# A change to a kernel

A Trainium2 kernel in Tile. Each change is traced through the code before it is run; then its result is given, and at the end why.

## The inputs

From the reference program:

~~~python
kernel_name = 'mk_gnn_resnorm_d4_gnn_r16_839b92'
~~~

The reference program's inputs, by name, type and shape:

~~~text
x: float32 [6250, 256]
src: int32 [106250]
dst: int32 [106250]
edge_weight: float32 [106250]
L0_gnn_w_self: float32 [256, 256]
L0_gnn_w_neigh: float32 [256, 256]
L1_gnn_W1: float32 [3, 256, 256]
L1_gnn_b1: float32 [3, 256]
L1_gnn_W2: float32 [3, 256, 256]
L1_gnn_b2: float32 [3, 256]
L1_gnn_eps: float32 [3]
L1_gnn_gamma: float32 [3, 256]
L1_gnn_beta: float32 [3, 256]
L2_gnn_W_gc: float32 [256, 256]
L2_gnn_b_gc: float32 [256]
L2_gnn_W_res: float32 [256, 256]
L2_gnn_b_res: float32 [256]
L2_gnn_Wg: float32 [256, 64]
L2_gnn_bg: float32 [64]
L2_gnn_w1: float32 [64, 256, 512]
L2_gnn_b1: float32 [64, 512]
L2_gnn_w2: float32 [64, 512, 256]
L2_gnn_b2: float32 [64, 256]
L2_gnn_gamma: float32 [256]
L2_gnn_beta: float32 [256]
L3_gnn_weight: float32 [256, 256]
L3_gnn_learnable_diag: float32 [256]
L3_gnn_bias: float32 [256]
~~~

## The kernel

This version passes the check below. Parts that the changes do not touch are left out, as marked.

~~~python
from contextlib import ExitStack
import concourse.bass as bass
import concourse.tile as tile
from concourse import mybir
from concourse._compat import with_exitstack
F32 = mybir.dt.float32
F16 = mybir.dt.float16
BF = mybir.dt.bfloat16
U8 = mybir.dt.uint8
I32 = mybir.dt.int32
U32 = mybir.dt.uint32
AF = mybir.ActivationFunctionType
OP = mybir.AluOpType
PSUM = bass.MemoryType.PSUM
DRAM = bass.MemoryType.DRAM
N = 6250
NT = 49
NP = NT * 128
LAST = N - (NT - 1) * 128
E = 106250
EP = 125
EC = E // EP
CT = 19
W = CT * 128
NET = (E + 127) // 128
D = 256
H = 512
NX = 64
CAP = 1024
# ... lines 30 to 36 left out
SPARSE3 = [b for b in range(NT) if b not in DENSE3]
NG = (NT + 5) // 6
HW = NG * 64
RUN = 80
WS = W + RUN
TBL = NT * WS
RR = NT + 2
SORT_STEPS = 10
AHEAD = 9
EVERY = 13
SORT_RATE = (11, 11, 13, 14)
SIZES = (512, 256, 128, 64)
SURE = (9, 13, 12, 40)
THREE = ((0, 0), (0, 1), (1, 0))
WN = 2 * H + 4 * D
WDVE = 512
MOST = (32, 64, 64, 64)
STEP = (4, 5, 6, 6)
EPS = 1e-5
LO = 2048.0
SLOTS = NX * CAP
DUMP = SLOTS
DUMPB = SLOTS + 2 * NP
class Banks:
    def __init__(self, pool, same=None, **bufs):
        self.pool, self.same, self.bufs = pool, same or {}, bufs
    def tile(self, shape, dt, name):
        name = self.same.get(name, name)
        return self.pool.tile(shape, dt, name=name, bufs=self.bufs.get(name, 1))
@with_exitstack
def tile_gnn(ctx: ExitStack, tc: tile.TileContext, x, xT, src, dst, ew,
# ... lines 68 to 72 left out
    def dram(name, shape, dt):
        if name in dbg:
            return dbg[name]
        pool = ctx.enter_context(tc.tile_pool(name="d_" + name, bufs=1, space=DRAM))
# ... lines 77 to 83 left out
    LG = dram("LG", [NP, NX], F32)
    X3 = dram("X3", [NP, D], F32)
    DG = dram("DG", [NP, 2], F32)
    TS = [dram(f"TS{i}", [NP, 2 * D], F16) for i in range(4)]
    ADJ = dram("ADJ", [ND, 128, NT * 128], F16)
    AGG = dram("AGG", [NP + 128, D], F32)
    REC = dram("REC", [DUMPB + 512, 2], I32)
# ... lines 91 to 93 left out
    SP = [mybir.EngineType.SP]
    cp = ctx.enter_context(tc.tile_pool(name="consts", bufs=1))
# ... lines 96 to 103 left out
    iofi = cp.tile([128, 128], I32, name="iofi")
    nc.gpsimd.iota(iofi, pattern=[[1, 128]], base=0, channel_multiplier=0)
    iopi = cp.tile([128, 2], I32, name="iopi")
    nc.gpsimd.iota(iopi, pattern=[[128, 2]], base=0, channel_multiplier=1)
    iof = cp.tile([128, 128], F32, name="iof")
    nc.vector.tensor_copy(iof, iofi)
    iof16 = cp.tile([128, 128], F16, name="iof16")
    nc.gpsimd.iota(iof16, pattern=[[1, 128]], base=0, channel_multiplier=0, allow_small_or_imprecise_dtypes=True)
    iop = cp.tile([128, 2], F32, name="iop")
    nc.vector.tensor_copy(iop, iopi)
    ones = cp.tile([128, 128], F32, name="ones")
    nc.vector.memset(ones, 1.0)
    ones16 = cp.tile([128, 128], F16, name="ones16")
    nc.vector.memset(ones16, 1.0)
    ident = cp.tile([128, 128], F32, name="ident")
    nc.vector.tensor_scalar(ident, iof, iop[:, 0:1], None, op0=OP.is_equal)
    below16 = cp.tile([128, 128], F16, name="below16")
    nc.vector.tensor_scalar(below16, iof, iop[:, 0:1], None, op0=OP.is_gt)
# ... lines 122 to 124 left out
    nc.vector.tensor_scalar(rowm, iop[:, 0:1], float(LAST), None, op0=OP.is_lt)
    onesl = cp.tile([128, 128], F32, name="onesl")
    nc.vector.tensor_scalar(onesl, ones, rowm, None, op0=OP.mult)
    edges = cp.tile([128, NT, CT], I32, name="edges")
    dloc = cp.tile([128, NT, CT], F32, name="dloc")
    prow_i = cp.tile([1, 64], I32, name="prow_i")
    bad_i = cp.tile([1, 1], I32, name="bad_i")
# ... lines 132 to 136 left out
    acc = [cp.tile([128, NX], F16, name=f"acc{i}") for i in range(2)]
    bad2_i = cp.tile([1, 1], I32, name="bad2_i")
# ... lines 139 to 141 left out
    hix = cp.tile([128, NT, CT], F16, name="hix")
    zero16 = cp.tile([128, 2 * NT], F16, name="zero16")
    nc.vector.memset(zero16, 0.0)
    recv = cp.tile([128, 2, 2], I32, name="recv")
# ... lines 146 to 148 left out
    xa = ctx.enter_context(tc.tile_pool(name="xa", bufs=1))
    P["xs"] = [[xa.tile([128, 2 * D], F16, name=f"xa{a}") for a in range(NT)], None]
    sctx = ExitStack()
    gps = sctx.enter_context(tc.tile_pool(name="gps", bufs=1, space=PSUM))
    sop = sctx.enter_context(tc.tile_pool(name="sop", bufs=2))
    with tc.tile_pool(name="prep", bufs=1) as pp, tc.tile_pool(name="prep_ps", bufs=1, space=PSUM) as pps:
        di = pp.tile([EP, EC + 1], I32, name="di")
# ... lines 156 to 159 left out
        nc.vector.tensor_scalar(tile0, iof[:, :64], 128.0, None, op0=OP.mult)
        has = pp.tile([EP, 64], F32, name="has")
        nc.vector.tensor_scalar(has, tile0[:EP], df[:, 0:1], None, op0=OP.is_gt)
        nxt = pp.tile([EP, 64], F32, name="nxt")
        nc.vector.tensor_scalar(nxt, tile0[:EP], df[:, EC:EC + 1], None, op0=OP.is_gt)
        nc.vector.tensor_tensor(has, has, nxt, OP.subtract)
        cnt = pp.tile([64, 4], F32, name="cnt")
        nc.vector.memset(cnt, 0.0)
        t128 = pp.tile([64, 1], F32, name="t128")
        nc.vector.tensor_scalar(t128, iop[:64, 0:1], 128.0, None, op0=OP.mult)
        for h in range(2):
# ... lines 171 to 174 left out
            nc.vector.tensor_scalar(jn[:, :z - a], sel[:, :z - a], t128, None, op0=OP.is_lt, op1=OP.add,
                                    accum_out=cnt[:, h:h + 1])
        wh = pp.tile([EP, 2], F32, name="wh")
        nc.vector.tensor_scalar(wh[:, 0:1], iop[:EP, 0:1], float(EC), None, op0=OP.mult)
        nc.vector.memset(wh[:, 1:2], 1.0)
        whp = pps.tile([64, 2], F32, name="whp")
        nc.tensor.matmul(whp, has, wh, start=True, stop=True)
        nc.vector.tensor_tensor(cnt[:, 2:3], cnt[:, 0:1], cnt[:, 1:2], OP.add)
        nc.vector.tensor_tensor(cnt[:, 2:3], cnt[:, 2:3], whp[:, 1:2], OP.mult)
        nc.vector.tensor_tensor(cnt[:, 2:3], cnt[:, 2:3], whp[:, 0:1], OP.add)
        nc.vector.tensor_scalar(cnt[:, 2:3], cnt[:, 2:3], float(E), 0.0, op0=OP.min, op1=OP.max)
        prp = pps.tile([1, 64], F32, name="prp")
        nc.tensor.transpose(prp, cnt[:, 2:3], ident[:64, :64])
# ... lines 188 to 191 left out
        nc.vector.tensor_tensor(junk, df[:, :EC], df[:, 1:], OP.is_gt)
        nc.vector.reduce_sum(flags[:EP, 0:1], junk, mybir.AxisListType.X)
        wide = pp.tile([1, NT], F32, name="wide")
        nc.vector.memset(prow[:, NT:NT + 1], float(E))
        nc.vector.tensor_tensor(wide, prow[:, 1:NT + 1], prow[:, :NT], OP.subtract)
        nc.vector.tensor_scalar(wide, wide, float(W), None, op0=OP.is_gt)
        nc.vector.reduce_sum(flags[0:1, 1:2], wide, mybir.AxisListType.X)
    def tile_edges(b):
        v = nc.values_load(prow_i[0:1, b:b + 1], engines=SP, min_val=0, max_val=E,
                           skip_runtime_bounds_check_because="a count of edges")
        dl = cp.tile([128, CT], I32, name="dl", bufs=4)
        for t, a in ((edges[:, b, :], src), (dl, dst), (wgt[:, b, :], ew)):
            nc.sync.dma_start(t, a[bass.ds(v, W)].rearrange("(p c) -> p c", c=CT))
        nc.vector.tensor_scalar(dloc[:, b, :], dl, float(128 * b), None, op0=OP.subtract)
    def tile_sources(pool, b):
        hi = pool.tile([128, 7, CT], I32, name="hi", bufs=2)
# ... lines 208 to 210 left out
        nc.vector.tensor_scalar(no, dloc[:, b:b + 7, :], 127.5, 1000.0, op0=OP.is_gt, op1=OP.mult)
# ... lines 212 to 218 left out
    def init_tables(pool):
        rp = pool.tile([128, SLOTS // 128, 2], I32, name="rp", bufs=1)
# ... lines 221 to 223 left out
        rq = pool.tile([128, 4, 2], I32, name="rq")
        nc.gpsimd.memset(rq, 0)
        nc.gpsimd.iota(rq[:, :, 1], pattern=[[0, 4]], base=2 * NP, channel_multiplier=1)
        nc.sync.dma_start(REC[DUMPB:, :].rearrange("(p j) w -> p j w", p=128), rq)
        nc.vector.memset(acc[0], 0.0)
# ... lines 229 to 244 left out
    def one_hot(pool, v, w, name, bufs, dt=F16, io=None):
# ... lines 246 to 250 left out
    def one_hot_act(pool, v, name, bufs):
        n = v.shape[1]
        t = pool.tile([128, n, 128], F16, name=name, bufs=bufs)
# ... lines 254 to 257 left out
    def init_runs():
        m = sop.tile([128, 2 * RR], F32, name="ru_m", bufs=1)
        f = sop.tile([128, 2 * RR], F32, name="ru_f", bufs=1)
        for h in range(2):
            o = h * RR
            nc.vector.tensor_scalar(f[:, o:o + NT - 1], iof[:, :NT - 1], 1.0, None, op0=OP.add)
# ... lines 264 to 266 left out
        nc.vector.tensor_scalar(P["pass"], f, iop[:, 0:1], None, op0=OP.is_equal)
        ex = sop.tile([128, 1], F32, name="ru_e", bufs=1)
        nc.vector.tensor_scalar(ex, iop[:, 0:1], NT - 0.5, None, op0=OP.is_gt)
# ... lines 270 to 274 left out
        nc.vector.tensor_scalar(half, iop[:, 0:1], RR - 0.5, None, op0=OP.is_gt)
        row = sop.tile([128, 1], F32, name="ru_r", bufs=1)
        nc.vector.scalar_tensor_tensor(row, half, float(-RR), iop[:, 0:1], op0=OP.mult, op1=OP.add)
        P["step"] = sop.tile([128, 2], F32, name="ru_c", bufs=1)
        nc.vector.tensor_scalar(P["step"][:, 1:2], half, float(TBL), None, op0=OP.mult)
        nc.vector.tensor_scalar(m[:, 0:1], row, NT - 0.5, float(RUN), op0=OP.is_gt, op1=OP.mult)
        nc.vector.tensor_tensor(P["step"][:, 0:1], P["step"][:, 1:2], m[:, 0:1], OP.add)
        nc.vector.tensor_scalar(m[:, 0:1], row, NT + 0.5, float(RUN), op0=OP.is_gt, op1=OP.mult)
        nc.vector.tensor_tensor(P["step"][:, 0:1], P["step"][:, 0:1], m[:, 0:1], OP.add)
        P["dump"] = sop.tile([128, 1], F32, name="ru_d", bufs=1)
        nc.vector.tensor_scalar(P["dump"], iop[:, 0:1], float(RUN), float(2 * TBL), op0=OP.mult, op1=OP.add)
        at = sop.tile([128, 2], F32, name="at", bufs=2)
        nc.vector.tensor_scalar(m[:, 0:1], row, NT - 0.5, None, op0=OP.is_lt)
        nc.vector.tensor_tensor(m[:, 0:1], m[:, 0:1], row, OP.mult)
        nc.vector.scalar_tensor_tensor(at[:, 0:1], m[:, 0:1], float(WS), P["step"][:, 0:1], op0=OP.mult, op1=OP.add)
        nc.vector.scalar_tensor_tensor(at[:, 1:2], m[:, 0:1], float(WS), P["step"][:, 1:2], op0=OP.mult, op1=OP.add)
        nc.vector.tensor_scalar(at[:, 1:2], at[:, 1:2], float(W), None, op0=OP.add)
        P["at"] = at
        P["left"] = sop.tile([128, CT, CT], F16, name="ru_l", bufs=1)
        nc.vector.tensor_tensor(P["left"], iof16[:, :CT, None].to_broadcast([128, CT, CT]),
                                iof16[:, None, :CT].to_broadcast([128, CT, CT]), OP.is_gt)
    def sort_stream():
# ... lines 297 to 303 left out
        def ranks3(b):
            h = hix[:, b, :]
            eq = sop.tile([128, CT, CT], F16, name="eq", bufs=1)
# ... lines 307 to 311 left out
            jk = sop.tile([128, CT, NT], F16, name="sj", bufs=1)
            nc.vector.tensor_tensor(jk, S["ha"], S["pre"][:, None, :].to_broadcast([128, CT, NT]), OP.mult)
            rk = sop.tile([128, CT], F32, name="rk", bufs=1)
            nc.vector.reduce_sum(rk, jk, mybir.AxisListType.X)
            nc.vector.tensor_tensor(rk, rk, own, OP.add)
            S["rk"] = rk
        def places(b):
# ... lines 319 to 321 left out
            nc.vector.tensor_scalar(rot, hix[:, b, :], float(b), None, op0=OP.subtract)
            nc.vector.tensor_scalar(neg, rot, 0.0, float(NT), op0=OP.is_lt, op1=OP.mult)
            nc.vector.tensor_tensor(rot, rot, neg, OP.add)
            nc.vector.tensor_scalar(m, rk, RUN - 0.5, None, op0=OP.is_gt)
            nc.vector.tensor_scalar(half, rk, 2 * RUN - 0.5, None, op0=OP.is_gt)
            nc.vector.tensor_tensor(half, half, m, OP.add)
            nc.vector.scalar_tensor_tensor(jp, half, float(-RUN), rk, op0=OP.mult, op1=OP.add)
            nc.vector.scalar_tensor_tensor(sp, m, float(NT - 1), half, op0=OP.mult, op1=OP.add)
            nc.vector.tensor_tensor(sp, sp, rot, OP.add)
            nc.vector.tensor_scalar(neg, rot, 0.5, None, op0=OP.is_gt)
            nc.vector.tensor_tensor(neg, neg, m, OP.mult)
            nc.vector.scalar_tensor_tensor(neg, rk, 3 * RUN - 0.5, neg, op0=OP.is_gt, op1=OP.add)
# ... lines 334 to 336 left out
            nc.vector.tensor_scalar(v1, v1, float(16384 * b + 1), None, op0=OP.add)
            S["sp"], S["jp"], S["v1"] = sp, jp, v1
        def hots(b, a, z):
# ... lines 340 to 344 left out
            S["jm"] = one_hot(sop, S["jp"][:, a:z], RUN, "jm", 1, F32, iof)
# ... lines 346 to 359 left out
        def out1(b):
# ... lines 361 to 363 left out
            cnt = sop.tile([RR, 2], F32, name="cnt", bufs=2)
            jk = sop.tile([RR, RUN], F32, name="cj", bufs=1)
            nc.vector.tensor_scalar(jk, run[:RR], 0.0, None, op0=OP.is_gt, op1=OP.add, accum_out=cnt[:, 1:2])
            u = sop.tile([RR, 2], F32, name="u", bufs=2)
            nc.vector.tensor_scalar(u, at[:RR], P["main"][:RR], None, op0=OP.mult)
            nc.vector.tensor_tensor(u[:, 0:1], u[:, 0:1], cnt[:, 1:2], OP.add)
            ok = sop.tile([128, 2], F32, name="ok2", bufs=2)
            n = 2 * RR
            nc.vector.tensor_tensor(ok[:n, 0:1], at[:n, 0:1], at[:n, 1:2], OP.is_le)
            nc.vector.tensor_tensor(ok[:n, 1:2], at[:n, 0:1], P["dump"][:n], OP.subtract)
            nc.vector.tensor_tensor(ok[:n, 1:2], ok[:n, 1:2], ok[:n, 0:1], OP.mult)
            nc.vector.tensor_tensor(ok[:n, 1:2], ok[:n, 1:2], P["dump"][:n], OP.add)
            ix = sop.tile([128, 1], I32, name="rix", bufs=3)
# ... lines 377 to 384 left out
            at = sop.tile([128, 2], F32, name="at", bufs=2)
            nc.vector.tensor_tensor(at[:n], st, P["step"][:n], OP.add)
            P["at"] = at
        def out3(b):
            pt = gps.tile([RUN, 2 * RR], F32, name="pre")
            nc.tensor.transpose(pt, S["rs"], ident[:2 * RR, :2 * RR])
            rt = sop.tile([RUN, 2 * RR], F32, name="rt", bufs=1)
            nc.scalar.activation(rt, pt, AF.Copy)
# ... lines 393 to 408 left out
        bb = sop.tile([1, 2], F32, name="bb", bufs=1)
# ... lines 410 to 420 left out
    def degree_stream(ps):
# ... lines 422 to 440 left out
        tot = ps.tile([128, NT], F32, name="g1")
        nc.tensor.matmul(tot, ones, deg[:, 0, :], start=True, stop=True)
        ov = sop.tile([128, NT], F32, name="ov", bufs=1)
        nc.vector.tensor_scalar(ov, tot, float(W), None, op0=OP.is_gt)
        nc.vector.reduce_sum(flags[:, 2:3], ov, mybir.AxisListType.X)
        fp = ps.tile([1, 6], F32, name="g1")
# ... lines 447 to 453 left out
    def transposed(wk, ps, rows, name):
        pt = ps.tile([128, 2, 128], F32, name="pt")
# ... lines 456 to 460 left out
    def product(ps, pairs, n=D, name="g2"):
# ... lines 462 to 504 left out
        at = transposed(wk, ps, a, "at")
# ... lines 506 to 509 left out
        nc.scalar.activation(sq, p, AF.Square, accum_out=ss)
# ... lines 511 to 543 left out
            p1 = ps.tile([128, 2, 128], F32, name="g1")
# ... lines 545 to 558 left out
            nc.vector.scalar_tensor_tensor(u, u, r, P["be", l], op0=OP.mult, op1=OP.add)
# ... lines 560 to 580 left out
    def stage2(wk, ps, o, agg, x2):
# ... lines 582 to 590 left out
        mt = transposed(wk, ps, m, "at")
# ... lines 592 to 609 left out
    def route(wk, ps, b, lg):
# ... lines 611 to 622 left out
        pre = ps.tile([128, NX], F32, name="g1")
# ... lines 624 to 626 left out
        jk = wk.tile([128, NX], F32, name="jk")
        for k in range(2):
            nc.vector.scalar_tensor_tensor(jk, iof[:, :NX], ef[:, k:k + 1], pre, op0=OP.is_equal, op1=OP.mult,
                                           accum_out=rk[:, k:k + 1])
        nc.vector.tensor_tensor(acc[(b + 1) % 2], acc[b % 2], oh, OP.add)
        ok = wk.tile([128, 2], F32, name="ok")
        nc.vector.tensor_scalar(ok, rk, float(CAP), None, op0=OP.is_lt)
# ... lines 634 to 639 left out
        nc.vector.scalar_tensor_tensor(sl, ef, float(CAP), rk, op0=OP.mult, op1=OP.add)
# ... lines 641 to 656 left out
        xb = wk.tile([128, D], F32, name="hb")
# ... lines 658 to 660 left out
        x3, xb = pre
# ... lines 662 to 672 left out
    live = []
# ... lines 674 to 680 left out
    def gathers(wk, gp, ps, table, wgt, tiles, pre, stage, degrees=False):
# ... lines 682 to 705 left out
    def products(wk, ap, ps, par, pre, stage):
        for j, b in enumerate(DENSE):
            pr = pre(wk, 128 * b)
            agg = ps.tile([128, 2 * D], F32, name="agg")
            for a in range(NT):
                if a % 7 == 0:
                    m = ap.tile([128, 7, 128], F16, name="m")
# ... lines 713 to 717 left out
    def blocks3(wk, bp, ps, pre, stage):
# ... lines 719 to 723 left out
        def columns(s):
# ... lines 725 to 732 left out
            vi = bp.tile([RUN, RR], I32, name="vi", bufs=2)
            nc.vector.tensor_scalar(vi, raw[:, 0, :], -1.0, 0.0, op0=OP.add, op1=OP.max)
            hi = bp.tile([RUN, RR], I32, name="vh", bufs=2)
# ... lines 736 to 738 left out
            hh = bp.tile([RUN, RR], I32, name="vj", bufs=2)
# ... lines 740 to 743 left out
            wh = bp.tile([RUN, RR], F16, name="wh", bufs=2)
            nc.vector.tensor_copy(wh, w2[:, 1, :])
            nc.vector.tensor_copy(w2[:, 0, :], wh)
            nc.vector.tensor_tensor(w2[:, 1, :], w2[:, 1, :], w2[:, 0, :], OP.subtract)
            return at, w2
        def hots(s, k, at, w2):
# ... lines 750 to 753 left out
            od = bp.tile([RUN, GB, 128], F16, name="od", bufs=3)
            oh = bp.tile([RUN, GB, 128], F16, name="oh", bufs=2)
# ... lines 756 to 758 left out
            ow = bp.tile([RUN, 2, GB, 128], F16, name="ow", bufs=3)
# ... lines 760 to 797 left out
    def counts(bp, ps):
        iow = bp.tile([128, 2 * HW], F16, name="iow", bufs=1)
# ... lines 800 to 804 left out
        for j, b in enumerate(DENSE):
            hi = bp.tile([128, CT], I32, name="bhi")
            nc.vector.tensor_scalar(hi, edges[:, b, :], 7, None, op0=OP.arith_shift_right)
            gi = bp.tile([128, CT], I32, name="bgi")
# ... lines 809 to 815 left out
            for k in range(1, 6):
                nc.vector.tensor_scalar(t, dg, float(k), float(16 ** k - 1), op0=OP.is_equal, op1=OP.mult)
                nc.vector.tensor_tensor(va, va, t, OP.add)
            ky = bp.tile([128, CT], F32, name="bky")
            nc.vector.tensor_scalar(t, dloc[:, b, :], 127.5, None, op0=OP.is_lt, op1=OP.add,
                                    accum_out=got[:, 1, j:j + 1])
            nc.vector.tensor_scalar(dg, dloc[:, b, :], 127.5, 1e6, op0=OP.is_gt, op1=OP.mult)
            nc.vector.tensor_tensor(dg, dg, dloc[:, b, :], OP.add)
            nc.vector.scalar_tensor_tensor(ky, gi, 128.0, dg, op0=OP.mult, op1=OP.add)
            nc.vector.tensor_scalar(ky, ky, float(-HW), None, op0=OP.add)
# ... lines 826 to 836 left out
            m = bp.tile([128, NT, 128], F16, name="bm", bufs=1)
            mv = m[:, :NT - 1, :].rearrange("p (g t e) d -> p g t e d", t=3, e=2)
            for q in range(3):
                ng = min(4, NG - 4 * q)
                nc.vector.reduce_max(big[:, j, q:q + 1], ps_q[q][:, :ng, :], mybir.AxisListType.XY)
                pi = bp.tile([128, 4, 128], I32, name="bpi", bufs=2)
                nc.scalar.activation(pi[:, :ng, :], ps_q[q][:, :ng, :], AF.Copy)
                for e in range(2):
                    dgs = bp.tile([128, 4, 128], I32, name="bds", bufs=2)
# ... lines 846 to 851 left out
                    if ng == 4:
                        nc.scalar.activation(mv[:, 4 * q:4 * q + ng, :, e, :], by[:, :ng, 0:3, :], AF.Copy,
                                             accum_out=got[:, 0, 5 * j + 2 * q + e:5 * j + 2 * q + e + 1])
                    elif not e:
                        nc.scalar.activation(m[:, NT - 1:, :], by[:, :ng, 0, :], AF.Copy,
                                             accum_out=got[:, 0, 5 * j + 4:5 * j + 5])
# ... lines 858 to 861 left out
        nc.vector.tensor_tensor(flags[:, 4:5], s2[:, 0:1], s2[:, 1:2], OP.subtract)
        nc.vector.tensor_scalar(big, big, float(2 ** 24), None, op0=OP.is_ge)
# ... lines 864 to 876 left out
    def slow_layer(wk, ps, table, weighted, pre, stage, src=src, dst=dst):
# ... lines 878 to 881 left out
        with tc.For_i(0, NET * 128, 128) as i:
            si = wk.tile([128, 1], I32, name="ssi")
            nc.sync.dma_start(si, src[bass.ds(i, 128)].rearrange("(p c) -> p c", c=1))
            di = wk.tile([128, 1], I32, name="sdi")
            nc.sync.dma_start(di, dst[bass.ds(i, 128)].rearrange("(p c) -> p c", c=1))
            dr = wk.tile([1, 128], I32, name="sdr")
            nc.sync.dma_start(dr, dst[bass.ds(i, 128)].rearrange("(p c) -> p c", p=1))
            sf = wk.tile([128, 1], F32, name="ssf")
            nc.vector.tensor_scalar(sf, si, float(NP - 1), None, op0=OP.min)
            sg = wk.tile([128, 1], I32, name="ssg")
# ... lines 892 to 903 left out
            pb = ps.tile([128, 128], F32, name="g1")
# ... lines 905 to 908 left out
            nc.vector.tensor_scalar(before, iof, iop[:, 0:1], None, op0=OP.is_lt)
            nb = wk.tile([128, 1], F32, name="snb")
            jk = wk.tile([128, 128], F32, name="sjk")
            nc.vector.tensor_tensor(jk, eq, before, OP.mult)
            nc.vector.reduce_sum(nb, jk, mybir.AxisListType.X)
            first = wk.tile([128, 2], F32, name="sfi")
            nc.vector.tensor_scalar(first[:, 0:1], nb, 0.5, None, op0=OP.is_lt)
            nc.vector.tensor_scalar(first[:, 1:2], df, float(N), None, op0=OP.is_lt)
            nc.vector.tensor_tensor(first[:, 0:1], first[:, 0:1], first[:, 1:2], OP.mult)
            dump = wk.tile([128, 1], F32, name="sdu")
            nc.vector.tensor_scalar(dump, iop[:, 0:1], float(NP), None, op0=OP.add)
            nc.vector.tensor_tensor(df, df, dump, OP.subtract)
            nc.vector.scalar_tensor_tensor(df, df, first[:, 0:1], dump, op0=OP.mult, op1=OP.add)
            ix = wk.tile([128, 1], I32, name="six")
            nc.vector.tensor_copy(ix, df)
            pm = ps.tile([128, D], F32, name="g2")
# ... lines 925 to 935 left out
    def slow_degrees(wk, ps):
        deg = wk.tile([128, 2, NT], F32, name="sdeg")
        nc.vector.memset(deg, 0.0)
        with tc.For_i(0, NET * 128, 128) as i:
            no = wk.tile([128, 1], F32, name="sno")
            for k, arr in ((1, dst), (0, src)):
                v = wk.tile([128, 1], I32, name="ssi")
                nc.sync.dma_start(v, arr[bass.ds(i, 128)].rearrange("(p c) -> p c", c=1))
                hi = wk.tile([128, 1], I32, name="sdi")
# ... lines 945 to 949 left out
                if k:
                    nc.vector.tensor_scalar(no, hf, NT - 0.5, 1000.0, op0=OP.is_gt, op1=OP.mult)
                nc.vector.tensor_tensor(hf, hf, no, OP.add)
                r = wk.tile([128, 128], F16, name="sro")
                nc.vector.tensor_scalar(r, iof16, lo, None, op0=OP.is_equal)
                a = wk.tile([128, NT], F16, name="sao")
                nc.vector.tensor_scalar(a, iof16[:, :NT], hf, None, op0=OP.is_equal)
                p = ps.tile([128, NT], F32, name="g1")
# ... lines 958 to 966 left out
    with tc.tile_pool(name="wk0", bufs=2) as wk, tc.tile_pool(name="gp0", bufs=22) as gp, \
            tc.tile_pool(name="bp", bufs=2) as bp, tc.tile_pool(name="ps0", bufs=1, space=PSUM) as ps:
        P["w0s"] = wload(wk, w0s, D, "w0s_t")
        P["w0n"] = wload(wk, w0n, D, "w0n_t")
        ps0 = Banks(ps, {"g2": "pt"}, agg=2)
# ... lines 972 to 980 left out
    with tc.tile_pool(name="xb", bufs=1) as xb, tc.tile_pool(name="wk", bufs=2) as wk, \
            tc.tile_pool(name="wl", bufs=2) as wl, tc.tile_pool(name="gp", bufs=16) as gp, \
            tc.tile_pool(name="ap", bufs=5) as ap, tc.tile_pool(name="ps", bufs=1, space=PSUM) as ps:
        P["xs"][1] = [xb.tile([128, 2 * D], F16, name=f"xb{a}") for a in range(NT)]
# ... lines 985 to 988 left out
        def weights(l):
            if l == 3:
                P["Wgc"] = wload(wl, Wgc, D, "W1_t")
                P["Wres"] = wload(wl, Wres, D, "W2_t")
                P["Wg"] = wload(wl, Wg, NX, "Wg_t")
# ... lines 994 to 996 left out
                P["bg"] = bcast(wl, bg, NX, "bg_t")
# ... lines 998 to 1002 left out
            if l < 2:
# ... lines 1004 to 1008 left out
                nc.vector.tensor_scalar(big[1], big[0], 60000.0, None, op0=OP.is_gt)
# ... lines 1010 to 1037 left out
    with tc.If(badv > 0):
        with tc.tile_pool(name="swk", bufs=1) as wk, tc.tile_pool(name="sps", bufs=1, space=PSUM) as ps:
# ... lines 1040 to 1046 left out
                tin, tout = ((X1, H1), (H1, H2), (H2, None))[l]
                slow_layer(wk, ps, tin, False, pre1(tin, l), stage1(l, tout))
            P["Wgc"], P["Wres"] = wload(wk, Wgc, D, "W1_t"), wload(wk, Wres, D, "W2_t")
            P["Wg"] = wload(wk, Wg, NX, "Wg_t")
            P["bx"] = bcast(wk, bgc, D, "b2_t")
            br = bcast(wk, bres, D, "ga_t")
            nc.vector.tensor_tensor(P["bx"], P["bx"], br, OP.add)
            P["bg"] = bcast(wk, bg, NX, "bg_t")
            slow_layer(wk, ps, X2S, False, pre2, stage2)
            for b in range(NT):
                nc.sync.dma_start(P["xs"][0][b].bitcast(F32), rows(XG, 128 * b))
            init_tables(wk)
# ... lines 1059 to 1133 stand in the diff
            T = min(size, 128)
            A = min(size, 256) // T
            if half == 0:
                shared["ev"] = nc.values_load(meta[0:1, kind, 0, i:i + 1], engines=SP, min_val=0, max_val=NX - 1,
                                              skip_runtime_bounds_check_because="an expert")
                shared["bv"] = nc.values_load(meta[0:1, kind, 1, i:i + 1], engines=SP, min_val=0, max_val=DUMPB,
                                              skip_runtime_bounds_check_because="a row of REC")
            rc = mk.tile([128, 2, 2], I32, name="rc", bufs=12)
            nc.sync.dma_start(rc[:T, :A, :], REC[bass.ds(shared["bv"] + 256 * half, size if size < 256 else 256), :]
                              .rearrange("(a p) w -> p a w", p=T))
            yield
            xb = mk.tile([128, 2, D], F32, name="xb", bufs=4)
            for a in range(A):
                nc.gpsimd.indirect_dma_start(out=xb[:T, a, :], out_offset=None, in_=XG,
                                             in_offset=bass.IndirectOffsetOnAxis(ap=rc[:T, a, 0:1], axis=0))
            yield
# ... lines 1150 to 1160 stand in the diff
                nc.gpsimd.tensor_copy(bb, wt[:, WN:])
            wh, bb = shared["wh"], shared["bb"]
            w1 = wh[:, :, :2 * H].rearrange("p o (k h) -> p o k h", k=2)
            w2 = wh[:, :, 2 * H:].rearrange("p o (k d) -> p o k d", k=4)
            bb1, bb2 = bb[:, :4], bb[:, 4:]
# ... lines 1166 to 1172 stand in the diff
            ht = mk.tile([128, 2, 2, 256], F16, name="ht")
            nc.scalar.activation(ht[:, 0, :, :n], pt[:, :, :n], AF.Copy)
            nc.vector.tensor_tensor(ht[:, 1, :, :n], pt[:, :, :n], ht[:, 0, :, :n], OP.subtract)
            yield
            p1 = ps.tile([128, 4, 256], F32, name="g1")
            hf = mk.tile([128, 4, 256], F32, name="hf", bufs=2)
            h1 = mk.tile([128, 2, 4, 256], F16, name="h1", bufs=2)
            for c in range(4):
                for m, (k, u, v) in enumerate((k, u, v) for k in range(2) for u, v in THREE):
                    nc.tensor.matmul(p1[:, c, :n], w1[:, u, k, c * 128:(c + 1) * 128], ht[:, v, k, :n],
                                     start=(m == 0), stop=(m == 5))
            for c in range(4):
                nc.scalar.activation(hf[:, c, :n], p1[:, c, :n], AF.Gelu, scale=1.0 / 16, bias=bb1[:, c:c + 1])
            nc.scalar.activation(h1[:, 0, :, :n], hf[:, :, :n], AF.Copy)
            nc.vector.tensor_tensor(h1[:, 1, :, :n], hf[:, :, :n], h1[:, 0, :, :n], OP.subtract)
            yield
            yield
            p2 = ps.tile([128, 2, D], F32, name="g2")
# ... lines 1191 to 1194 left out
            yo = mk.tile([128, 2, D], F32, name="yo", bufs=4)
            nc.vector.scalar_tensor_tensor(yo[:T, :A, :], p2[:T, :A, :], 1.0 / 16,
                                           bb2[:T, None, :].to_broadcast([T, A, D]), op0=OP.mult, op1=OP.add)
            yield
            yield
            for a in range(A):
                st = nc.gpsimd.indirect_dma_start(
                    out=YT, out_offset=bass.IndirectOffsetOnAxis(ap=rc[:T, a, 1:2], axis=0), in_=yo[:T, a, :],
                    in_offset=None, bounds_check=2 * NP - 1, oob_is_err=False)
                for other in scat:
                    tc.declare_no_dep(st.ins, other.ins, reason="every token and choice has a row of its own")
                scat.append(st)
        def units(chunks):
            parts = []
            for kind, i in chunks:
                shared = {}
                parts += [unit(kind, i, h, shared) for h in range(2 if SIZES[kind] > 256 else 1)]
            going = []
            with tc.manual_schedule(engines={mybir.EngineType.PE, mybir.EngineType.Pool}):
                for u in parts + [None] * 12:
                    if u is not None:
                        going.append(u)
                    for g in reversed(list(going)):
                        if next(g, going) is going:
                            going.remove(g)
        mixed = sorted(((i + 0.5) / SURE[k], k, i) for k in range(4) for i in range(SURE[k]))
        units([(k, i) for _, k, i in mixed])
        more = nc.values_load(tot_i[0:1, 4:5], min_val=0, max_val=1, skip_runtime_bounds_check_because="a flag")
        with tc.If(more > 0):
            for k in range(4):
                totv = nc.values_load(tot_i[0:1, k:k + 1], min_val=0, max_val=MOST[k],
                                      skip_runtime_bounds_check_because="a count of chunks")
                for i0 in range(SURE[k], MOST[k], STEP[k]):
# ... lines 1228 to 1230 left out
    cp3 = ctx.enter_context(tc.tile_pool(name="cp3", bufs=1))
    wgt3 = cp3.tile([128, NT, CT], F32, name="wgt3")
    with tc.tile_pool(name="bk", bufs=5) as bk, tc.tile_pool(name="bl", bufs=1) as bl, \
            tc.tile_pool(name="bps", bufs=1, space=PSUM) as ps, \
            tc.manual_schedule(engines={mybir.EngineType.SP}):
# ... lines 1236 to 1239 left out
        def load2(t, o, n, name, eng, bufs=4):
# ... lines 1241 to 1245 left out
        nc.vector.tensor_tensor(gd, vals[:, :, 1], vals[:, :, 0], OP.subtract)
# ... lines 1247 to 1262 left out
        for b in range(NT):
# ... lines 1264 to 1267 left out
            nc.vector.tensor_tensor(ys[b], ys[b], mean, OP.subtract)
# ... lines 1269 to 1271 left out
        for b in range(0, NT, 7):
# ... lines 1273 to 1275 left out
            vi = bk.tile([128, 7, CT], I32, name="l3i", bufs=3)
# ... lines 1277 to 1283 left out
        for b0, n in pairs:
            xx = x2.pop(b0)
            for b in range(b0, b0 + n):
# ... lines 1287 to 1290 left out
                mr = bk.tile([128, 1], F32, name="mr")
                nc.vector.scalar_tensor_tensor(mr, m, -1.0, r, op0=OP.mult, op1=OP.mult)
                nc.scalar.activation(ys[b], t, AF.Identity, scale=r, bias=mr)
                nc.scalar.dma_start(rows(X3, 128 * b), ys[b])
    with tc.tile_pool(name="wk3", bufs=2) as wk, tc.tile_pool(name="gp3", bufs=24) as gp, \
            tc.tile_pool(name="bp3", bufs=2) as bp, \
            tc.tile_pool(name="ps3", bufs=1, space=PSUM) as ps:
# ... lines 1298 to 1308 left out
    with tc.If(badv > 0):
        with tc.tile_pool(name="swk3", bufs=1) as wk, tc.tile_pool(name="sps3", bufs=1, space=PSUM) as ps:
# ... lines 1311 to 1313 left out
def layout(x, src, dst, edge_weight, L0_gnn_w_self, L0_gnn_w_neigh, L1_gnn_W1, L1_gnn_b1, L1_gnn_W2, L1_gnn_b2,
# ... lines 1315 to 1324 left out
    w1 = np.asarray(L2_gnn_w1).reshape(NX, 2, 128, H).transpose(0, 2, 1, 3).reshape(NX, 128, 2 * H)
    w2 = np.asarray(L2_gnn_w2).reshape(NX, 4, 128, D).transpose(0, 2, 1, 3).reshape(NX, 128, 4 * D)
    b1 = np.asarray(L2_gnn_b1).reshape(NX, 4, 128).transpose(0, 2, 1)
    b2 = np.broadcast_to(np.asarray(L2_gnn_b2)[:, None, :], (NX, 128, D))
# ... lines 1329 to 1356 left out
~~~

## The check

Each version is built for the chip and then run in the instruction-level simulator with its race detector on. The run must end, and the outputs must be finite and agree with the reference within bounds. A version can fail by a data race, a semaphore race, a deadlock, NaN or inf, wrong values, a read of memory that it has not written, or a refusal by the build. The simulator fills memory that was never written with NaN and refuses most reads of bytes that still belong to an earlier tile. Tile gives a tile its slot at its first write; tiles of one tag take their slots in the order in which the code first writes them, while other ready work may be reordered; a deadlock over slots is found when the kernel is built.

## Change 1, to the kernel above

~~~diff
--- before.py
+++ after.py
@@ -1059,75 +1059,76 @@
             P["scat"] = []
             for b in range(NT):
                 route(wk, ps, b, load(wk, LG, 128 * b, "lg", NX))
-    with tc.tile_pool(name="mw", bufs=5) as mw, tc.tile_pool(name="mk", bufs=2) as mk, \
+    with tc.tile_pool(name="mw", bufs=4) as mw, tc.tile_pool(name="mk", bufs=2) as mk, \
             tc.tile_pool(name="mps", bufs=2, space=PSUM) as ps:
-        cn = ps.tile([128, NX], F32, name="g2")
-        nc.tensor.matmul(cn, ones16, acc[NT % 2], start=True, stop=True)
-        cnt = mk.tile([128, NX], F32, name="cnt", bufs=1)
-        nc.vector.tensor_copy(cnt, cn)
-        nc.vector.tensor_scalar(cnt, cnt, float(CAP), None, op0=OP.min)
-        num = mk.tile([128, 4, NX], F32, name="num", bufs=1)
-        tab = mk.tile([128, 4, NX], F32, name="tab", bufs=1)
-        q, r, a = num[:, 0, :], tab[:, 2, :], num[:, 1, :]
-        jk = mk.tile([128, NX], F32, name="jk", bufs=1)
-        nc.vector.tensor_scalar(q, cnt, 511.5, None, op0=OP.is_gt)
-        nc.vector.scalar_tensor_tensor(q, cnt, 1023.5, q, op0=OP.is_gt, op1=OP.add)
-        nc.vector.scalar_tensor_tensor(r, q, -512.0, cnt, op0=OP.mult, op1=OP.add)
-        nc.vector.tensor_scalar(jk, r, 384.5, None, op0=OP.is_gt)
-        nc.vector.tensor_tensor(q, q, jk, OP.add)
-        nc.vector.tensor_scalar(jk, r, 384.5, None, op0=OP.is_lt)
-        nc.vector.tensor_tensor(r, r, jk, OP.mult)
-        nc.vector.tensor_scalar(a, r, 128.5, None, op0=OP.is_gt)
-        nc.vector.scalar_tensor_tensor(r, a, -256.0, r, op0=OP.mult, op1=OP.add)
-        nc.vector.tensor_scalar(num[:, 2, :], r, 64.5, None, op0=OP.is_gt)
-        nc.vector.tensor_scalar(num[:, 3, :], r, 0.5, None, op0=OP.is_gt)
-        nc.vector.tensor_tensor(num[:, 3, :], num[:, 3, :], num[:, 2, :], OP.subtract)
-        nc.vector.tensor_scalar(tab[:, 0, :], iof[:, :NX], float(CAP), None, op0=OP.mult)
-        nc.vector.scalar_tensor_tensor(tab[:, 1, :], q, 512.0, tab[:, 0, :], op0=OP.mult, op1=OP.add)
-        for k in (2, 3):
-            nc.vector.scalar_tensor_tensor(tab[:, k, :], a, 256.0, tab[:, 1, :], op0=OP.mult, op1=OP.add)
-        ends = [mk.tile([128, 4, NX], F32, name=f"ends{i}", bufs=1) for i in range(2)]
-        nc.vector.tensor_copy(ends[0], num)
-        cur = 0
-        for n in (1, 2, 4, 8, 16, 32):
-            a, o = ends[cur], ends[1 - cur]
-            nc.vector.tensor_copy(o[:, :, :n], a[:, :, :n])
-            nc.vector.tensor_tensor(o[:, :, n:], a[:, :, n:], a[:, :, :NX - n], OP.add)
-            cur = 1 - cur
-        end, beg = ends[cur], ends[1 - cur]
-        nc.vector.tensor_tensor(beg, end, num, OP.subtract)
-        mt = mk.tile([128, 4, 2], F32, name="mt", bufs=1)
-        tmp = mk.tile([128, 4, 4], F32, name="tmp", bufs=1)
-        ic = iop[:, 0:1]
-        for k in range(4):
-            e, ba, us, of = (tmp[:, k, n:n + 1] for n in range(4))
-            nc.vector.tensor_scalar(jk, end[:, k, :], ic, None, op0=OP.is_le, op1=OP.add, accum_out=e)
-            nc.vector.tensor_scalar(jk, end[:, k, :], ic, None, op0=OP.is_gt)
-            nc.vector.scalar_tensor_tensor(jk, beg[:, k, :], ic, jk, op0=OP.is_le, op1=OP.mult)
-            jj = mk.tile([128, NX], F32, name="jj", bufs=1)
-            nc.vector.scalar_tensor_tensor(jj, jk, 1.0, tab[:, k, :], op0=OP.mult, op1=OP.mult, accum_out=ba)
-            if k == 0:
-                nc.vector.scalar_tensor_tensor(jj, jk, 1.0, beg[:, k, :], op0=OP.mult, op1=OP.mult, accum_out=of)
-                nc.vector.tensor_tensor(of, ic, of, OP.subtract)
-                nc.vector.scalar_tensor_tensor(ba, of, 512.0, ba, op0=OP.mult, op1=OP.add)
-            nc.vector.tensor_tensor(us, end[:, k, NX - 1:NX], ic, OP.is_gt)
-            nc.vector.tensor_scalar(ba, ba, float(-DUMPB), None, op0=OP.add)
-            nc.vector.tensor_tensor(ba, ba, us, OP.mult)
-            nc.vector.tensor_scalar(mt[:, k, 1:2], ba, float(DUMPB), None, op0=OP.add)
-            nc.vector.tensor_scalar(mt[:, k, 0:1], e, float(NX - 1), None, op0=OP.min)
-        mr = ps.tile([1, 8, 128], F32, name="g1")
-        for k in range(4):
-            for n in range(2):
-                nc.tensor.matmul(mr[:, 2 * k + n, :], mt[:, k, n:n + 1], ident, start=True, stop=True)
-        meta = mk.tile([1, 4, 2, 128], I32, name="meta", bufs=1)
-        nc.vector.tensor_copy(meta.rearrange("o k n i -> o (k n) i"), mr)
-        tot = mk.tile([1, 6], F32, name="tot", bufs=1)
-        nc.vector.memset(tot[:, 4:5], 0.0)
-        for k in range(4):
-            nc.vector.tensor_copy(tot[:, k:k + 1], end[0:1, k, NX - 1:NX])
-            nc.vector.scalar_tensor_tensor(tot[:, 4:5], tot[:, k:k + 1], float(SURE[k]), tot[:, 4:5], op0=OP.is_gt, op1=OP.max)
-        tot_i = mk.tile([1, 5], I32, name="tot_i", bufs=1)
-        nc.vector.tensor_copy(tot_i, tot[:, :5])
+        with tc.tile_pool(name="mm", bufs=1) as mm:
+            cn = ps.tile([128, NX], F32, name="g2")
+            nc.tensor.matmul(cn, ones16, acc[NT % 2], start=True, stop=True)
+            cnt = mm.tile([128, NX], F32, name="cnt", bufs=1)
+            nc.vector.tensor_copy(cnt, cn)
+            nc.vector.tensor_scalar(cnt, cnt, float(CAP), None, op0=OP.min)
+            num = mm.tile([128, 4, NX], F32, name="num", bufs=1)
+            tab = mm.tile([128, 4, NX], F32, name="tab", bufs=1)
+            q, r, a = num[:, 0, :], tab[:, 2, :], num[:, 1, :]
+            jk = mm.tile([128, NX], F32, name="jk", bufs=1)
+            nc.vector.tensor_scalar(q, cnt, 511.5, None, op0=OP.is_gt)
+            nc.vector.scalar_tensor_tensor(q, cnt, 1023.5, q, op0=OP.is_gt, op1=OP.add)
+            nc.vector.scalar_tensor_tensor(r, q, -512.0, cnt, op0=OP.mult, op1=OP.add)
+            nc.vector.tensor_scalar(jk, r, 384.5, None, op0=OP.is_gt)
+            nc.vector.tensor_tensor(q, q, jk, OP.add)
+            nc.vector.tensor_scalar(jk, r, 384.5, None, op0=OP.is_lt)
+            nc.vector.tensor_tensor(r, r, jk, OP.mult)
+            nc.vector.tensor_scalar(a, r, 128.5, None, op0=OP.is_gt)
+            nc.vector.scalar_tensor_tensor(r, a, -256.0, r, op0=OP.mult, op1=OP.add)
+            nc.vector.tensor_scalar(num[:, 2, :], r, 64.5, None, op0=OP.is_gt)
+            nc.vector.tensor_scalar(num[:, 3, :], r, 0.5, None, op0=OP.is_gt)
+            nc.vector.tensor_tensor(num[:, 3, :], num[:, 3, :], num[:, 2, :], OP.subtract)
+            nc.vector.tensor_scalar(tab[:, 0, :], iof[:, :NX], float(CAP), None, op0=OP.mult)
+            nc.vector.scalar_tensor_tensor(tab[:, 1, :], q, 512.0, tab[:, 0, :], op0=OP.mult, op1=OP.add)
+            for k in (2, 3):
+                nc.vector.scalar_tensor_tensor(tab[:, k, :], a, 256.0, tab[:, 1, :], op0=OP.mult, op1=OP.add)
+            ends = [mm.tile([128, 4, NX], F32, name=f"ends{i}", bufs=1) for i in range(2)]
+            nc.vector.tensor_copy(ends[0], num)
+            cur = 0
+            for n in (1, 2, 4, 8, 16, 32):
+                a, o = ends[cur], ends[1 - cur]
+                nc.vector.tensor_copy(o[:, :, :n], a[:, :, :n])
+                nc.vector.tensor_tensor(o[:, :, n:], a[:, :, n:], a[:, :, :NX - n], OP.add)
+                cur = 1 - cur
+            end, beg = ends[cur], ends[1 - cur]
+            nc.vector.tensor_tensor(beg, end, num, OP.subtract)
+            mt = mm.tile([128, 4, 2], F32, name="mt", bufs=1)
+            tmp = mm.tile([128, 4, 4], F32, name="tmp", bufs=1)
+            ic = iop[:, 0:1]
+            for k in range(4):
+                e, ba, us, of = (tmp[:, k, n:n + 1] for n in range(4))
+                nc.vector.tensor_scalar(jk, end[:, k, :], ic, None, op0=OP.is_le, op1=OP.add, accum_out=e)
+                nc.vector.tensor_scalar(jk, end[:, k, :], ic, None, op0=OP.is_gt)
+                nc.vector.scalar_tensor_tensor(jk, beg[:, k, :], ic, jk, op0=OP.is_le, op1=OP.mult)
+                jj = mm.tile([128, NX], F32, name="jj", bufs=1)
+                nc.vector.scalar_tensor_tensor(jj, jk, 1.0, tab[:, k, :], op0=OP.mult, op1=OP.mult, accum_out=ba)
+                if k == 0:
+                    nc.vector.scalar_tensor_tensor(jj, jk, 1.0, beg[:, k, :], op0=OP.mult, op1=OP.mult, accum_out=of)
+                    nc.vector.tensor_tensor(of, ic, of, OP.subtract)
+                    nc.vector.scalar_tensor_tensor(ba, of, 512.0, ba, op0=OP.mult, op1=OP.add)
+                nc.vector.tensor_tensor(us, end[:, k, NX - 1:NX], ic, OP.is_gt)
+                nc.vector.tensor_scalar(ba, ba, float(-DUMPB), None, op0=OP.add)
+                nc.vector.tensor_tensor(ba, ba, us, OP.mult)
+                nc.vector.tensor_scalar(mt[:, k, 1:2], ba, float(DUMPB), None, op0=OP.add)
+                nc.vector.tensor_scalar(mt[:, k, 0:1], e, float(NX - 1), None, op0=OP.min)
+            mr = ps.tile([1, 8, 128], F32, name="g1")
+            for k in range(4):
+                for n in range(2):
+                    nc.tensor.matmul(mr[:, 2 * k + n, :], mt[:, k, n:n + 1], ident, start=True, stop=True)
+            meta = mk.tile([1, 4, 2, 128], I32, name="meta", bufs=1)
+            nc.vector.tensor_copy(meta.rearrange("o k n i -> o (k n) i"), mr)
+            tot = mm.tile([1, 6], F32, name="tot", bufs=1)
+            nc.vector.memset(tot[:, 4:5], 0.0)
+            for k in range(4):
+                nc.vector.tensor_copy(tot[:, k:k + 1], end[0:1, k, NX - 1:NX])
+                nc.vector.scalar_tensor_tensor(tot[:, 4:5], tot[:, k:k + 1], float(SURE[k]), tot[:, 4:5], op0=OP.is_gt, op1=OP.max)
+            tot_i = mk.tile([1, 5], I32, name="tot_i", bufs=1)
+            nc.vector.tensor_copy(tot_i, tot[:, :5])
         scat = []
         def unit(kind, i, half, shared):
             size = SIZES[kind]
@@ -1150,11 +1151,11 @@
             if half == 0:
                 wt = mw.tile([128, WPK], F32, name="wt")
                 nc.sync.dma_start(wt, wpk[bass.ds(shared["ev"], 1)].rearrange("o p f -> (o p) f"))
-                bb = shared["bb"] = mk.tile([128, 4 + D], F32, name="bb", bufs=4)
+                bb = shared["bb"] = mk.tile([128, 4 + D], F32, name="bb", bufs=6)
             yield
             yield
             if half == 0:
-                wh = shared["wh"] = mw.tile([128, 2, WN], F16, name="wh", bufs=3)
+                wh = shared["wh"] = mw.tile([128, 2, WN], F16, name="wh", bufs=6)
                 nc.scalar.activation(wh[:, 0, :WN - WDVE], wt[:, :WN - WDVE], AF.Copy, scale=16.0)
                 nc.vector.tensor_scalar(wh[:, 0, WN - WDVE:], wt[:, WN - WDVE:WN], 16.0, None, op0=OP.mult)
                 nc.vector.scalar_tensor_tensor(wh[:, 1, :], wt[:, :WN], 16.0, wh[:, 0, :], op0=OP.mult, op1=OP.subtract)
@@ -1166,7 +1167,7 @@
             yield
             yield
             n = T * A
-            pt = ps.tile([128, 2, 256], F32, name="pt", bufs=1)
+            pt = ps.tile([128, 2, 256], F32, name="pt", bufs=2)
             for a in range(A):
                 for k in range(2):
                     nc.tensor.transpose(pt[:, k, a * T:(a + 1) * T], xb[:T, a, k * 128:(k + 1) * 128], ident[:T, :T])
~~~

### Trace

1. Hunks in order.
 - Hunk 1: pool `mw` default bufs goes from 5 to 4, which touches tag `wt`. A nested pool `mm` (bufs=1) takes `cnt, num, tab, jk, ends0, ends1, mt, tmp, jj, tot`. `meta` and `tot_i` stay in `mk`; `cn` (tag g2) and `mr` (tag g1) stay in PSUM pool `ps`. The arithmetic is re-indented.
 - Hunk 2: `bb` bufs 4 to 6 and `wh` bufs 3 to 6.
 - Hunk 3: PSUM tag `pt` bufs 1 to 2.

2. Re-indented block, compared line by line. The operations and their order match: q, r, a, the prefix doubling over n = 1..32, the k loop, the eight matmuls into `mr`, then the copies to `meta` and `tot_i`. Only the pool of ten tiles differs. Each is written before it is read: `tot[:, 4:5]` by the memset, `tot[:, 0:4]` by the copies. `tot_i` reads `tot[:, :5]`, so column 5, never written, is not touched.

3. Is an `mm` tile read after `mm` closes? The printed code below the block uses `meta` (in `unit`), `tot_i` (both `values_load` calls), `ident`, `REC`, `XG`, `wpk` and `YT`. `unit` binds its own `a`, `n`, `wh` and `bb`. Neither `end`, `jk`, `tab` nor `cnt` appears in the printed body of `unit`, in `units` or in the overflow loop. Lines 1191-1194 and 1228-1230 are left out; they sit at the p2 matmuls and the overflow loop's call, and are not judged here. `meta` and `tot_i` live in `mk`, which spans all their readers.

4. Can bytes freed by `mm` be overwritten while a slow instruction still reads them? Any later tile there is a Tile tile, and its first write depends on the release of the earlier one, which depends on all accessors. The only engine left to finish is VectorE, on `nc.vector.tensor_copy(tot_i, tot[:, :5])` and on `mt` via the matmuls. No raw address or manual semaphore is involved. The shape also occurs elsewhere: `sop` is opened before `prep`, and `init_runs` allocates from it in code outside `prep`.

5. Stages of `unit`, counting yields: 0 loads `rc`, 1 gathers `xb`, 2 loads `wt`, 3 is empty, 4 makes `wh` and fills `bb`, 5 is empty, 6 does `pt` and `ht`, 7 does `p1` and `h1`, 8 is empty, 9 does `p2` and `yo`, 10 is empty, 11 scatters. `reversed(list(going))` runs the newest unit first within a tick. At tick 0 unit 0 is at stage 0; at tick 4 unit 4 is at 0 and unit 0 at 4; at tick 11 all twelve stages are occupied; the twelve `None` entries drain the last units.

6. `wt` with 4 slots. When unit u writes at stage 2, u-1 (stage 3) and u-2 (stage 4, emitted later in the same tick) still hold theirs. That is 3 live slots. The fifth tile, of unit 4 at tick 6, needs unit 0's slot, whose last readers (`wh` writes and `nc.gpsimd.tensor_copy(bb, wt[:, WN:])`) were emitted at tick 4. No write waits on an instruction that stands later in the code, even with every unit a half 0. Half-1 units take no `wt`, which only lowers the need.

7. `wh` with 6 slots. It is written at stage 4 and read by `p1` at 7 and `p2` at 9. When u writes, units u-1..u-5 may hold one, u-5 reading at stage 9 later in that tick: 6 live. With a two-half chunk at u-6 and u-5, the half-1 unit owns no tile but keeps u-6's alive: u..u-4 plus u-6, again 6. So the write never needs a slot whose release is still ahead. Does the old count of 3 contradict this? With 3, the write on ScalarE and VectorE could be held back until PE finished older units, since those queues are not under manual order; 6 only removes that holding.

8. `bb` with 6 slots. It gets its slot at the Pool copy in stage 4, not at the `tile()` call in stage 2. It is read as `bb1` at 7 and `bb2` at 9, so the span is the same as `wh` and 6 suffices. Pool is manually ordered: in a tick it issues the stage-1 gather, the stage-4 copy, then the stage-11 scatter. Could the copy block a scatter or gather it depends on? With every unit a half 0, for unit 6 at tick 10 the seventh tile needs unit 0's slot, read by `yo` at tick 9. That `yo` needs PE work fed by gathers issued at tick 1. The chain runs backward in code, so no cycle forms.

9. `pt` with 2 slots. The tile is 2*256*4 = 2048 B, one bank. PE transposes at stage 6, ScalarE writes `ht[:, 0]`, VectorE then subtracts and depends on that result. The next unit's transposes go to the other bank. Can PE write a bank while VectorE reads it? Unit 2 reuses unit 0's bank only after both `ht` readers of unit 0. The Trainium skill's PSUM page puts collisions per bank and quadrant, and two live tiles here are in different banks.

10. PSUM sum inside `mps`: g2 is 2048 B times 2 = 2 banks; g1 is 4*256*4 = 4096 B times 2 = 4 banks; `pt` is 2 banks. Total 8 of 8, 16384 B. It was 7. It fits only if no other PSUM pool is open. `prep_ps`, `ps0`, `ps` and `sps` are closed `with` blocks. `gps` hangs on `sctx`, whose close is in left-out code. Nothing printed in `mps` or later uses `gps` or `sop`.

11. SBUF. `wt` slices imply WPK = 2048 + 260 = 2308 floats, 9232 B; four are 36928. `wh` is 8192 B; six are 49152. `mk`: xb 8192, bb 6*1040 = 6240, ht 4096, hf 8192, h1 8192, yo 8192, meta 4096, rc and tot_i under 500: about 47.7 KB. `xa` is 49*1024 = 50176. Printed `consts` (edges, dloc, hix, iotas, ones, ident) plus `wgt` come to about 18 KB. Sum about 202000 B, plus `mm` at about 5 KB if counted at once: about 207000 against about 208 KiB. Hidden `consts` lines leave this total unformed, but the printed part fits. Net growth is -9232 + 24576 + 2080, near 17.4 KB, since `mm` lies on top of `mw` and `mk`.

12. Overflow branch: `units` reuses the same tags, with STEP chunks per call, so the live counts in steps 6-8 bound it too.

13. Weighing. No ordering, naming or value fault was found, and the slot counts 4, 6 and 6 cover the pipeline's live spans 3, 6 and 6. The riskiest new accesses are the eighth PSUM bank and the extra 17 KB of SBUF; the printed sums close both, with left-out constants and the unseen `sctx` close as the remaining doubt toward a build refusal. The forecast is a pass.

Verdict before the run: it passes the check (chance of passing: 83 in 100).

### Result

The version passed the check.

## Why change 1 passed

A near version deadlocked:

~~~text
DeadlockException: Deadlock detected!
Tile wh_55519 (needed by I-55520, InstActivation from kernel.py::1158) is waiting for a slot of tag 'wh' (without tag= or offset=, a tile's tag is its name) of pool 'mw' (bufs=3); all of that tag's slots are held by wh_55456, wh_55473, wh_55496.
Tile xb_55571 (needed by I-55574, InstDMACopy from kernel.py::1147) is waiting for a slot of tag 'xb' (without tag= or offset=, a tile's tag is its name) of pool 'mk' (bufs=4); all of that tag's slots are held by xb_55449, xb_55463, xb_55486, xb_55515.
[cut]
~~~

From that version to this one (the hunks that bear on the fault; 2 others are left out):

~~~diff
--- before.py
+++ after.py
@@ -1151,9 +1152,9 @@
                 wt = mw.tile([128, WPK], F32, name="wt")
                 nc.sync.dma_start(wt, wpk[bass.ds(shared["ev"], 1)].rearrange("o p f -> (o p) f"))
-                bb = shared["bb"] = mk.tile([128, 4 + D], F32, name="bb", bufs=4)
+                bb = shared["bb"] = mk.tile([128, 4 + D], F32, name="bb", bufs=6)
             yield
             yield
             if half == 0:
-                wh = shared["wh"] = mw.tile([128, 2, WN], F16, name="wh", bufs=3)
+                wh = shared["wh"] = mw.tile([128, 2, WN], F16, name="wh", bufs=6)
                 nc.scalar.activation(wh[:, 0, :WN - WDVE], wt[:, :WN - WDVE], AF.Copy, scale=16.0)
                 nc.vector.tensor_scalar(wh[:, 0, WN - WDVE:], wt[:, WN - WDVE:WN], 16.0, None, op0=OP.mult)
@@ -1211,5 +1212,5 @@
                 parts += [unit(kind, i, h, shared) for h in range(2 if SIZES[kind] > 256 else 1)]
             going = []
-            with tc.manual_schedule(engines={mybir.EngineType.PE, mybir.EngineType.Pool, mybir.EngineType.Activation, mybir.EngineType.DVE}):
+            with tc.manual_schedule(engines={mybir.EngineType.PE, mybir.EngineType.Pool}):
                 for u in parts + [None] * 12:
                     if u is not None:
~~~

The place likeliest to break is the `wh` rotation. A tile is first written at stage 4 and last read by `p2` at stage 9, newest unit first. So up to six are live: u to u-5. `name="wh", bufs=6` covers that, so no `wh` write waits on an instruction later in the code.

The near version had `bufs=3` and put `mybir.EngineType.Activation` and `mybir.EngineType.DVE` into the manual order. Unit u's `wh` activation then needs unit u-3's slot, which is at stage 7 in the same tick. That slot is freed only after u-3's `p2`, which needs u-3's Gelu, which stands behind the waiting activation on the same engine. The message fits: the waiting `wh_55519` belongs to an `InstActivation`, with all three slots held. `xb_55571` likely stalls downstream, because PE stops.

The rule is from the code and the message: a write held in a fixed engine order must not need a slot whose release needs work that stands behind that write on the same engine. The kernel before the change also had three slots and passed, protected by the manual order naming PE and Pool alone, so a ready Gelu could go first. Six slots with all four engines manual is not run.

On a chip. No chip run of this version is shown, and a pass in the simulator leaves that open.

The trace in hindsight. Step 7 holds: six live `wh` tiles against six slots, recounted the same, half-1 case included. With PE and Pool alone in manual order, three slots had passed too.

Step 4 is false: "The only engine left to finish is VectorE". The eight PE matmuls read `mt`, also an `mm` tile, as its own next words admit. Its `init_runs` comparison rests on calls left out.

No step counts `xb`: stages 1 to 6 give six live against four slots, so a Pool gather does wait on a later PE transpose. No cycle follows, since those transposes need only earlier Pool and PE work and unordered ScalarE, VectorE and SP work.

Step 12 rests on left-out lines, as does step 10's close of `sctx`. The pass settles that eight banks and the roughly 17.4 KB growth fit.

To carry over. When a change alters a tag's slot count in a software pipeline, or puts more engines under manual order, count live tiles from first write to last read, and check whether the releasing instruction, or any instruction it needs, stands behind the waiting write on the same manually ordered engine.
